# A change to a kernel

A Trainium2 kernel in Tile for eight cores. Each change is traced through the code before it is run; then its result is given, and at the end why.

## The inputs

From the reference program:

~~~python
kernel_name = 'mk_flamingo_gated_d1_seqx_r8_bcef39'
~~~

The reference program's inputs, by name, type and shape, before any split over the cores:

~~~text
x: bfloat16 [8, 128, 128]
ctx_1024: bfloat16 [8, 128, 128]
g_xattn: bfloat16 [1]
g_ffn: bfloat16 [1]
L0_xattn_wq_w: bfloat16 [128, 128]
L0_xattn_wq_b: bfloat16 [128]
L0_xattn_wk_w: bfloat16 [128, 128]
L0_xattn_wk_b: bfloat16 [128]
L0_xattn_wv_w: bfloat16 [128, 128]
L0_xattn_wv_b: bfloat16 [128]
L0_xattn_wc_w: bfloat16 [128, 128]
L0_xattn_wc_b: bfloat16 [128]
L0_ffn_Wr: bfloat16 [128, 8]
L0_ffn_W1: bfloat16 [8, 128, 512]
L0_ffn_b1: bfloat16 [8, 512]
L0_ffn_W2: bfloat16 [8, 512, 128]
L0_ffn_b2: bfloat16 [8, 128]
~~~

## The kernel

This version passes the check below.

~~~python
import math
from concourse import mybir
F32 = mybir.dt.float32
BF = mybir.dt.bfloat16
I32 = mybir.dt.int32
ACT = mybir.ActivationFunctionType
ALU = mybir.AluOpType
T = 128
D = 128
E = 8
F = 512
NCORE = 8
W2 = 13
def input_shard_spec():
    return {
        "x": (("core_a", "core_b", "hbm"), None, None),
        "ctx_1024": (("core_a", "core_b", "hbm"), None, None),
    }
def kernel(tc, ins, outs):
    nc = tc.nc
    with (
        tc.sbuf_pool(name="w", bufs=1) as wp,
        tc.sbuf_pool(name="s", bufs=1) as sp,
        tc.psum_pool(name="ps", bufs=1) as ps,
        tc.manual_schedule(),
    ):
        body(tc, nc, ins, outs[0], wp, sp, ps)
def body(tc, nc, ins, out, wp, sp, ps):
    A = "L0_xattn_"
    M = "L0_ffn_"
    pe, dve, act, pool, sync = nc.tensor, nc.vector, nc.scalar, nc.gpsimd, nc.sync
    def sb(shape, name, dt=F32):
        return sp.tile(shape, dt, name=name)
    def pt(shape, name, bank, dt=F32):
        return ps.tile(shape, dt, name=name, tag=f"bank{bank}")
    def load(eng, shape, src, name, dt=BF):
        t = wp.tile(shape, dt, name=name)
        eng.dma_start(out=t[:], in_=src)
        return t
    b1 = wp.tile([T, F], BF, name="b1")
    b2 = wp.tile([T, D], BF, name="b2")
    brow = [wp.tile([T, D], BF, name=f"brow{i}") for i in range(2)]
    dve.memset(brow[0][:], 0.0)
    onesm = sb([T, T], "onesm", BF)
    dve.memset(onesm[:], 1.0)
    ones1 = onesm[0:1, :]
    dve.memset(brow[1][:], 0.0)
    pool.dma_start(out=brow[0][0:1, :], in_=ins[A + "wk_b"][None, :])
    gx = load(pool, [T, 1], ins["g_xattn"][None, :].to_broadcast([T, 1]), "gx")
    wr = load(pool, [D, E], ins[M + "Wr"][:, :], "wr")
    pool.dma_start(out=brow[1][0:1, :], in_=ins[A + "wq_b"][None, :])
    gf = load(pool, [T, 1], ins["g_ffn"][None, :].to_broadcast([T, 1]), "gf")
    x = load(sync, [T, D], ins["x"][0, :, :], "x")
    ctx = load(sync, [T, D], ins["ctx_1024"][0, :, :], "ctx")
    wk = load(sync, [D, D], ins[A + "wk_w"][:, :], "wk")
    wq = load(sync, [D, D], ins[A + "wq_w"][:, :], "wq")
    wc = load(sync, [D, D], ins[A + "wc_w"][:, :], "wc")
    wv = load(sync, [D, D], ins[A + "wv_w"][:, :], "wv")
    bv = load(sync, [D, 1], ins[A + "wv_b"][:, None], "bv")
    bcc = load(sync, [D, 1], ins[A + "wc_b"][:, None], "bcc")
    w1 = [wp.tile([D, 2, F], BF, name=f"w1_{i}") for i in range(4)]
    w2 = [wp.tile([D, 2, 4, D], BF, name=f"w2_{i}") for i in range(4)]
    for i in range(4):
        sync.dma_start(out=w1[i][:], in_=ins[M + "W1"][2 * i : 2 * i + 2, :, :].rearrange("e d f -> d e f"))
    for i in range(4):
        sync.dma_start(
            out=w2[i][:], in_=ins[M + "W2"][2 * i : 2 * i + 2, :, :].rearrange("e (p c) d -> p e c d", c=4)
        )
    act.preload_act_table_set("natural_log_exp_and_others")
    ohp = sb([T, T], "ohp", BF)
    ramp = sb([1, T], "ramp", BF)
    dve.tensor_tensor_scan(ramp[:], ones1, ones1, -1.0, ALU.mult, ALU.add)
    neg1 = sb([1, T], "neg1", BF)
    dve.memset(neg1[:], -1.0)
    td = pt([T, T], "td", 0)
    pe.matmul(td[:], ones1, ramp[:], start=True, stop=False)
    pe.matmul(td[:], ramp[:], neg1[:], start=False, stop=True)
    eps = sb([T, 1], "eps")
    dve.memset(eps[:], 1e-5)
    dve.memset(brow[0][32:33, :], 1.0)
    e0 = sb([T, T], "e0", BF)
    dve.memset(e0[:], 0.0)
    dve.memset(e0[0:1, :], 1.0)
    ident = sb([T, T], "ident", BF)
    dve.tensor_scalar(ident[:], td[:], 0.0, None, ALU.is_equal)
    tdi = sb([T, T], "tdi", I32)
    dve.tensor_copy(tdi[:], td[:])
    cen = sb([T, T], "cen", BF)
    dve.tensor_scalar(cen[:], ident[:], -1.0 / D, None, ALU.add)
    tm = sb([T, T], "tm", I32)
    dve.tensor_scalar(tm[:], tdi[:], 7, None, ALU.bitwise_and)
    tme = sb([T, T], "tme")
    mcum = sb([T, T], "mcum", BF)
    tie = sb([T, E], "tie", BF)
    for e in range(E):
        pool.memset(tie[:, e : e + 1], -e * 2.0**-16 / T)
    pool.memset(b1[:], 0.0)
    pool.memset(b2[:], 0.0)
    pool.dma_start(out=b1[0:E, :], in_=ins[M + "b1"][:, :])
    pool.dma_start(out=b2[0:E, :], in_=ins[M + "b2"][:, :])
    ebase = sb([T, E], "ebase")
    pool.memset(ebase[:], math.e)
    id8 = sb([T, T, E], "id8", BF)
    pool.tensor_copy(id8[:], ident[:].unsqueeze(2).to_broadcast([T, T, E]))
    wpool = iter(range(100))
    def warm(n, bank):
        d = pt([T, T], f"warm{next(wpool)}", bank)
        for _ in range(n):
            pe.matmul(d[:], onesm[:], onesm[:], start=True, stop=True)
    st1 = sb([T, 6], "st1")
    dve.bn_stats(st1[:], x[:])
    dve.tensor_scalar(tme[:], tm[:], 0.0, None, ALU.is_equal)
    mv1 = sb([T, 2], "mv1")
    dve.bn_aggr(mv1[:], st1[:])
    dve.scalar_tensor_tensor(mcum[:], tdi[:], 0.0, tme[:], ALU.is_ge, ALU.mult)
    xTp = pt([T, T], "xTp", 1, BF)
    pe.transpose(xTp[:], x[:], ident[:])
    ctxTp = pt([T, T], "ctxTp", 0, BF)
    pe.transpose(ctxTp[:], ctx[:], ident[:])
    lv1 = sb([T, 1], "lv1")
    act.activation(lv1[:], mv1[:, 1:2], ACT.Ln, bias=eps[:])
    r1 = sb([T, 1], "r1")
    act.activation(r1[:], lv1[:], ACT.Exp, scale=-0.5)
    xT = sb([D, T], "xT", BF)
    act.copy(xT[:], xTp[:])
    e2 = sb([T, 1], "e2")
    act.activation(e2[:], gx[:], ACT.Exp, scale=2.0)
    ctxT = sb([D, T], "ctxT", BF)
    dve.tensor_copy(ctxT[:], ctxTp[:])
    dve.memset(brow[1][32:33, :], 1.0)
    dve.memset(ohp[:], 0.0)
    xn = sb([T, D], "xn", BF)
    dve.tensor_scalar(xn[:], x[:], mv1[:, 0:1], r1[:], ALU.subtract, ALU.mult)
    zka = pt([D, T], "zka", 2)
    zkb = pt([D, T], "zkb", 5)
    for z, o in ((zka, e0), (zkb, onesm)):
        pe.matmul(z[:], brow[0][:], o[:], start=True, stop=False)
    for z in (zka, zkb):
        pe.matmul(z[:], wk[:], ctxT[:], start=False, stop=True)
    xnTp = pt([T, T], "xnTp", 6, BF)
    pe.transpose(xnTp[:], xn[:], ident[:])
    wcTp = pt([T, T], "wcTp", 4, BF)
    pe.transpose(wcTp[:], wc[:], ident[:])
    wrcp = pt([D, E], "wrcp", 7)
    pe.matmul(wrcp[:], cen[:], wr[:], start=True, stop=True)
    k1e = sb([D, T], "k1e")
    act.activation(k1e[:], zka[:], ACT.Exp)
    tg = sb([T, 1], "tg")
    dve.tensor_scalar(tg[:], e2[:], 1.0, None, ALU.add)
    k1 = sb([D, T], "k1", BF)
    dve.scalar_tensor_tensor(k1[:], k1e[:], 1.0, zkb[:], ALU.min, ALU.max)
    xnT = sb([D, T], "xnT", BF)
    dve.tensor_copy(xnT[:], xnTp[:])
    dve.reciprocal(tg[:], tg[:])
    zqa = pt([D, T], "zqa", 1)
    zqb = pt([D, T], "zqb", 6)
    zv = pt([D, T], "zv", 3)
    pe.matmul(zv[:], wv[:], ctxT[:], start=True, stop=True)
    kc = pt([D, T], "kc", 0)
    pe.matmul(kc[:], mcum[:], k1[:], start=True, stop=True)
    for z, o in ((zqa, e0), (zqb, onesm)):
        pe.matmul(z[:], wq[:], xnT[:], start=True, stop=False)
        pe.matmul(z[:], brow[1][:], o[:], start=False, stop=True)
    wcT = sb([D, D], "wcT", BF)
    act.copy(wcT[:], wcTp[:])
    wrh = sb([D, E], "wrh", BF)
    act.copy(wrh[:], wrcp[:])
    lk = sb([D, T], "lk")
    act.activation(lk[:], kc[:], ACT.Ln)
    q1e = sb([D, T], "q1e")
    act.activation(q1e[:], zqa[:], ACT.Exp)
    rk = sb([D, T], "rk")
    act.activation(rk[:], lk[:], ACT.Exp, scale=-1.0)
    kv = sb([D, T], "kv")
    dve.scalar_tensor_tensor(kv[:], zv[:], bv[:], k1[:], ALU.add, ALU.mult)
    dve.tensor_scalar(tg[:], tg[:], -2.0, 1.0, ALU.mult, ALU.add)
    wrl = sb([D, E], "wrl", BF)
    dve.tensor_tensor(wrl[:], wrcp[:], wrh[:], ALU.subtract)
    gp = pt([D, E], "gp", 7)
    wccp = pt([D, D], "wccp", 4)
    pe.matmul(wccp[:], wcT[:], cen[:], start=True, stop=True)
    pe.matmul(gp[:], wcT[:], wrh[:], start=True, stop=False)
    pe.matmul(gp[:], wcT[:], wrl[:], start=False, stop=True)
    lg = pt([T, E], "lg", 2)
    x1 = pt([T, D], "x1", 6)
    pe.matmul(lg[:], onesm[:], tie[:], start=True, stop=False)
    pe.matmul(lg[:], xT[:], wrh[:], start=False, stop=False)
    pe.matmul(lg[:], xT[:], wrl[:], start=False, stop=False)
    pe.matmul(x1[:], xT[:], ident[:], start=True, stop=False)
    wcc = sb([D, D], "wcc", BF)
    act.copy(wcc[:], wccp[:])
    x1c = pt([T, D], "x1c", 4)
    pe.matmul(x1c[:], xT[:], cen[:], start=True, stop=False)
    gh = sb([D, E], "gh", BF)
    act.copy(gh[:], gp[:])
    bctb = sb([D, T], "bctb", BF)
    act.activation(bctb[:], bcc[:].to_broadcast([D, T]), ACT.Copy, scale=tg[:])
    q1 = sb([D, T], "q1")
    dve.scalar_tensor_tensor(q1[:], q1e[:], 1.0, zqb[:], ALU.min, ALU.max)
    kvk = sb([D, T], "kvk")
    dve.scalar_tensor_tensor(kvk[:], kv[:], tg[:], rk[:], ALU.mult, ALU.mult)
    attnT = sb([D, T], "attnT", BF)
    dve.tensor_tensor(attnT[:], kvk[:], q1[:], ALU.mult)
    gl = sb([D, E], "gl", BF)
    dve.tensor_tensor(gl[:], gp[:], gh[:], ALU.subtract)
    pe.matmul(x1c[:], bctb[:], cen[:], start=False, stop=False)
    pe.matmul(lg[:], bctb[:], wrh[:], start=False, stop=False)
    pe.matmul(lg[:], bctb[:], wrl[:], start=False, stop=False)
    pe.matmul(x1[:], bctb[:], ident[:], start=False, stop=False)
    pe.matmul(x1c[:], attnT[:], wcc[:], start=False, stop=True)
    pe.matmul(lg[:], attnT[:], gh[:], start=False, stop=False)
    pe.matmul(lg[:], attnT[:], gl[:], start=False, stop=True)
    pe.matmul(x1[:], attnT[:], wc[:], start=False, stop=True)
    warm(W2, 7)
    sq = sb([T, D], "sq")
    ss = sb([T, 1], "ss")
    act.activation(sq[:], x1c[:], ACT.Square, accum_out=ss[:])
    lv2 = sb([T, 1], "lv2")
    act.activation(lv2[:], ss[:], ACT.Ln, bias=eps[:], scale=1.0 / D)
    r2 = sb([T, 1], "r2")
    act.activation(r2[:], lv2[:], ACT.Exp, scale=-0.5)
    act.preload_act_table(ACT.Gelu)
    m8 = sb([T, E], "m8")
    dve.max(m8[:], lg[:])
    oh = ohp[:, 0:E]
    dve.tensor_scalar(oh, lg[:], m8[:, 0:1], None, ALU.is_ge)
    H = E // 2
    dg = [sb([T, T, H], f"dg{h}", BF) for h in range(2)]
    x1n = sb([T, D], "x1n", BF)
    for h in range(2):
        dve.tensor_tensor(
            dg[h][:],
            id8[:, :, H * h : H * h + H],
            ohp[:, H * h : H * h + H].unsqueeze(1).to_broadcast([T, T, H]),
            ALU.mult,
        )
        if h == 0:
            dve.tensor_scalar(x1n[:], x1c[:], r2[:], None, ALU.mult)
    ohTp = pt([T, T], "ohTp", 5, BF)
    pe.transpose(ohTp[:], ohp[:], ident[:])
    xm = [sb([D, 2, T], f"xm{i}", BF) for i in range(4)]
    xmp = [pt([D, T, 2], f"xmp{i}", (0, 1, 3, 4)[i]) for i in range(4)]
    for i in range(4):
        k = 2 * (i % 2)
        pe.matmul(xmp[i][:], x1n[:], dg[i // 2][:, :, k : k + 2], start=True, stop=True)
    ohT = sb([T, T], "ohT", BF)
    dve.tensor_copy(ohT[:], ohTp[:])
    def take(i, eng):
        (eng.copy if eng is act else eng.tensor_copy)(xm[i][:].rearrange("d e t -> d t e"), xmp[i][:])
    take(0, dve)
    take(1, act)
    df = sb([T, E], "df")
    dve.tensor_scalar(df[:], lg[:], m8[:, 0:1], r2[:], ALU.subtract, ALU.mult)
    ex = sb([T, E], "ex")
    pool.tensor_tensor(ex[:], ebase[:], df[:], ALU.pow)
    take(2, dve)
    take(3, act)
    x1s = sb([T, D], "x1s")
    tf = sb([T, 1], "tf")
    hp = [pt([D, T], f"hp{c}", (5, 7, 0, 2)[c]) for c in range(4)]
    gT = [sb([D, T], f"gT{c}", BF) for c in range(4)]
    def first(c, i):
        if i == 1:
            pe.matmul(hp[c][:], b1[:, c::4], ohT[:], start=False, stop=False)
        for k in range(2):
            pe.matmul(
                hp[c][:], w1[i][:, k, c::4], xm[i][:, k, :], start=(i == 0 and k == 0), stop=(i == 3 and k == 1)
            )
    for i in range(2):
        for c in range(4):
            first(c, i)
    for c in range(4):
        for i in (2, 3):
            first(c, i)
    for c in range(4):
        act.activation(gT[c][:], hp[c][:], ACT.Gelu)
    act.activation(tf[:], gf[:], ACT.Tanh)
    se = sb([T, 1], "se")
    dve.reduce_sum(se[:], ex[:], axis=mybir.AxisListType.X)
    pm = sb([T, 1], "pm")
    dve.reciprocal(pm[:], se[:])
    pmt = sb([T, 1], "pmt")
    dve.tensor_scalar(pmt[:], pm[:], tf[:], None, ALU.mult)
    act.copy(x1s[:], x1[:])
    groups = ((0, 1), (2, 3), (4, 5), (6,), (7,))
    ye = [pt([T, len(g), D], f"ye{i}", (3, 1, 4, 6, 5)[i]) for i, g in enumerate(groups)]
    ys = [sb([T, len(g), D], f"ys{i}", BF) for i, g in enumerate(groups)]
    def second(c, i):
        g = groups[i]
        k = g[0] % 2
        pe.matmul(
            ye[i][:], gT[c][:], w2[g[0] // 2][:, k : k + len(g), c, :], start=(c == 0), stop=(c == 3)
        )
    n = len(groups)
    order = [(0, 0), (1, 0), (0, 1), (1, 1), (2, 0), (3, 0), (2, 1), (3, 1)]
    order += [(c, i) for i in (2, 3, 4) for c in range(4)]
    for c, i in order:
        second(c, i)
    yp = pt([T, D], "yp", 7)
    pe.matmul(yp[:], ohT[:], b2[:], start=True, stop=False)
    for i in range(n):
        (dve.tensor_copy if i % 2 == 0 else act.copy)(ys[i][:], ye[i][:])
        for j, e in enumerate(groups[i]):
            pe.matmul(yp[:], dg[e // H][:, :, e % H], ys[i][:, j, :], start=False, stop=(e == E - 1))
    mine = sb([T, D], "mine", BF)
    dve.scalar_tensor_tensor(mine[:], yp[:], pmt[:], x1s[:], ALU.mult, ALU.add)
    every = sb([T, NCORE, D], "every", BF)
    with tc.collective(replica_groups=[list(range(8))], shared_outs=[every[:]], sems=1) as cc:
        (recv,) = cc.sems
        inc = cc.remote_dma_broadcast_einops(every[:], mine[:], remote_sem=recv, repeat="R p f -> S p R f")
        cc.wait_inc(recv, inc, acquire=[every[:]])
    sync.dma_start(out=out[:, :, :].rearrange("b t d -> t b d"), in_=every[:])
~~~

## The check

Each version is built for the chip and then run in the instruction-level simulator with its race detector on. The run must end, and the outputs must be finite and agree with the reference within bounds. A version can fail by a data race, a semaphore race, a deadlock, NaN or inf, wrong values, a read of memory that it has not written, or a refusal by the build. The simulator fills memory that was never written with NaN and refuses most reads of bytes that still belong to an earlier tile. Tile gives a tile its slot at its first write; tiles of one tag take their slots in the order in which the code first writes them, while other ready work may be reordered; a deadlock over slots is found when the kernel is built. The race detector takes semaphore waits and drains, with what follows from them, as order. Queue order serves between TensorE's matmuls and transposes, except in the row-tile case below; on another engine it does not order a compute instruction's write after an earlier compute instruction's read, whatever the distance. It also counts as data races, when nothing orders them, two engines on one PSUM bank and 32-partition quadrant, reads included; two matmuls from different row tiles of one tiling mode into one bank and quadrant; and two Pool instructions in which different Q7 cores both read or both write the same 16 partitions, the cores being counted from each operand's start partition. A wait on an engine's compute instruction covers its earlier compute instructions. Most reads of SBUF or PSUM bytes last written under another tensor's name are refused, padding included.

## Change 1, to the kernel above

~~~diff
--- before.py
+++ after.py
@@ -1,5 +1,7 @@
 import math
 from concourse import mybir
+from concourse.libnrt import PhysicalAddress
+from concourse.replica_groups import get_dma_mask_from_physical, logical_to_physical_core_id
 F32 = mybir.dt.float32
 BF = mybir.dt.bfloat16
 I32 = mybir.dt.int32
@@ -11,6 +13,8 @@
 F = 512
 NCORE = 8
 W2 = 13
+def root_mask(r):
+    return get_dma_mask_from_physical(logical_to_physical_core_id(r), logical_to_physical_core_id(0))
 def input_shard_spec():
     return {
         "x": (("core_a", "core_b", "hbm"), None, None),
@@ -102,6 +106,8 @@
     pool.memset(ebase[:], math.e)
     id8 = sb([T, T, E], "id8", BF)
     pool.tensor_copy(id8[:], ident[:].unsqueeze(2).to_broadcast([T, T, E]))
+    every = sb([T, NCORE, D], "every", BF)
+    pool.memset(every[:], 0.0)
     wpool = iter(range(100))
     def warm(n, bank):
         d = pt([T, T], f"warm{next(wpool)}", bank)
@@ -304,9 +310,27 @@
             pe.matmul(yp[:], dg[e // H][:, :, e % H], ys[i][:, j, :], start=False, stop=(e == E - 1))
     mine = sb([T, D], "mine", BF)
     dve.scalar_tensor_tensor(mine[:], yp[:], pmt[:], x1s[:], ALU.mult, ALU.add)
-    every = sb([T, NCORE, D], "every", BF)
+    sync.dma_start(out=out[0, :, :], in_=mine[:])
+    total = 0
+    for r in range(1, NCORE):
+        total += root_mask(r).bit_count()
     with tc.collective(replica_groups=[list(range(8))], shared_outs=[every[:]], sems=1) as cc:
         (recv,) = cc.sems
-        inc = cc.remote_dma_broadcast_einops(every[:], mine[:], remote_sem=recv, repeat="R p f -> S p R f")
-        cc.wait_inc(recv, inc, acquire=[every[:]])
-    sync.dma_start(out=out[:, :, :].rearrange("b t d -> t b d"), in_=every[:])
+        for arm in tc.SwitchCoreId([mybir.EngineType.Pool]):
+            rank = arm.logical % NCORE
+            node = arm.pa.node_id
+            root = logical_to_physical_core_id(arm.logical - rank, node)
+            if rank == 0:
+                cc.wait_entry_barrier(synchronizes=[every[:]])
+                cc.wait_inc(recv, total, acquire=[every[:]])
+            else:
+                to = PhysicalAddress.from_phys(root, node_id=node)
+                cc.remote_dma(
+                    every[:, rank, :],
+                    mine[:],
+                    remote_sem=recv,
+                    pid=to.pnc,
+                    routing_id=to.rid,
+                    dma_engine_mask=get_dma_mask_from_physical(arm.pa.phys, root),
+                )
+    sync.dma_start(out=out[1:, :, :].rearrange("b t d -> t b d"), in_=every[:, 1:, :])
~~~

### Trace

1. The diff, hunk by hunk.
   - Imports: `PhysicalAddress`, `get_dma_mask_from_physical`, `logical_to_physical_core_id`.
   - `root_mask(r)`: a host-time DMA engine mask for the path from logical core r to logical core 0.
   - `every` (SBUF, [128, 8, 128] bf16, 2048 bytes per partition) moves up to just after `id8`, and `pool.memset(every[:], 0.0)` is added.
   - The tail: the broadcast and its wait go. In come a DMA of `mine` to `out[0]`, a host sum `total`, a per-core switch on Pool, a wait on `recv` for rank 0, a `remote_dma` of `mine` to the root for ranks 1 to 7, and a DMA of `every[:, 1:, :]` to `out[1:]`.
   - No PSUM bank, PSUM tag or matmul is touched.

2. The moved `every`. The name is unchanged and the pool has one buffer per name, so total space does not grow. The memset writes 128 partitions × 1024 bf16 elements, all 2048 bytes of each row. Its neighbours on Pool are `pool.tensor_copy(id8[:], ...)` before and `pool.tensor_tensor(ex[:], ebase[:], df[:], ALU.pow)` after. Neither touches `every`, and GpSimd writing SBUF is legal. Does it delay `ex`? That could cost time only, since `ex` is ordered by its own data.

3. Could the final read of `every` meet unwritten bytes? On rank 0, slots 1 to 7 are written by the memset and then by the remote writes. On ranks 1 to 7, the memset alone writes slots 1 to 7. Every byte in `every[:, 1:, :]` therefore has a writer under the name `every`, and Tile's dependence tracking orders the local memset before the SP DMA. Nothing is NaN there.

4. The DRAM side. `sync.dma_start(out=out[0, :, :], in_=mine[:])` writes a [128, 128] block from a [128, 128] tile. The last line writes `out[1:]` as [128, 7, 128] from `every[:, 1:, :]`, also [128, 7, 128]. Indices 0 and 1..7 are disjoint and cover all eight. The dtype is bf16 in both sources, as `every` was before, so HWDGE is asked for no new cast. No DRAM overlap arises.

5. The semaphore on rank 0. `total` adds `root_mask(r).bit_count()` for r = 1, 2, ..., 7. The sender's mask is `get_dma_mask_from_physical(arm.pa.phys, root)`.
   - Sender rank 1: `arm.logical` is 1, rank is 1, and `root` is the physical id of logical 0. The arguments match `root_mask(1)`.
   - Rank 4 and rank 7 match in the same way.
   
   The Trainium skill says each participating DMA engine posts a strongly ordered increment, and only the full count means all the data landed. If a remote DMA posts one increment per engine of its mask, the sum is exact. The printed lines do not show the return value of `cc.remote_dma`, so the unit stays as the author's reading of it.

6. Can different increments meet that wait? Seven senders share `recv`, but there is a single wait, at the full total. No subset of the seven reaches it, so no earlier value is trusted. The skill's warning about two DMAs sharing one semaphore concerns waits at partial totals. There is no such wait here.

7. Does a sender's remote write race with the root's memset? The collective is declared with `shared_outs=[every[:]]`, and rank 0 calls `cc.wait_entry_barrier(synchronizes=[every[:]])`. The sender arms print no entry wait of their own. Whether `remote_dma` waits for the peers' entry itself is not printed. The removed broadcast printed no explicit entry wait either, which shows only that collective calls can contain one. No race follows from the printed lines.

8. Deadlock? Rank 0 waits on seven senders. Each sender needs its own `mine` and at most the entry of its peers. Rank 0 enters the collective without awaiting any payload, and no sender waits for a payload from the root. No cycle appears.

9. Is `mine` safe while the remote DMA and the SP DMA both read it? Two reads do not conflict, and nothing writes `mine` afterwards. On rank 0, `acquire=[every[:]]` ties the landed data to the later SP read. The final DMA reads slots 1..7 only, exactly those that the seven senders write with `every[:, rank, :]`, each a [128, 128] block.

10. Now the values, core by core. Before the change, `remote_dma_broadcast_einops(..., repeat="R p f -> S p R f")` put each core's tile into every core's `every`, and every core wrote the full eight-block result.
    - Rank 0 after the change: `out[0]` is its own tile and `out[1..7]` are the seven received tiles. That is the full result.
    - Rank 1: `out[0]` is rank 1's tile, which belongs at index 1. `out[1..7]` come from the local `every`, which only the memset wrote, so they are zeros.
    - Rank 4 and rank 7: the same pattern. The tile sits at index 0 and seven blocks hold zeros.

11. Does anything send the result back from the root? The `rank == 0` arm contains only two waits. The other arm sends only to `root`. No line after the switch moves data between cores. On seven of the eight cores the output is thus finite and far from the reference: seven blocks of zeros and one block from a different shard of `x` and `ctx_1024`.

12. Would those seven outputs be compared? The kernel shards its inputs over eight cores and names no shard for its output, and the passing kernel replicates the full result. The check asks that the outputs agree with the reference. Whether it reads only core 0's output is left out. If it does, the zeros do no harm, and the memset would serve merely to keep the idle reads defined. On the printed statement, the non-root outputs disagree.

13. Weighing. The semaphore total, memory coverage and DRAM indices close. The sender's entry synchronisation in step 7 rests on an unprinted builder method and is only a possible race. The zero blocks on ranks 1 to 7 are certain on every schedule, and wrong if those cores are compared. The forecast is wrong values, with considerable room for a pass if only the root's output is judged.

Verdict before the run: it gives wrong values (chance of passing: 42 in 100).

### Result

The version passed the check.

## Why change 1 passed

A near version read memory that it had not written, or went out of bounds:

~~~text
concourse.bass_interp.WorkerFailure: Worker process crashed during simulation: 2 (exit code 1), 3 (exit code 1), 4 (exit code 1), 5 (exit code 1), 6 (exit code 1), 7 (exit code 1)
Worker 2 raised RuntimeError: Attempt to read data for sbuf tensor every_460 (id: 100) accessed memory that's uninitialized
(The other workers' errors are in this exception's `raised`, and on stderr.)
~~~

From that version to this one:

~~~diff
--- before.py
+++ after.py
@@ -107,4 +107,6 @@
     id8 = sb([T, T, E], "id8", BF)
     pool.tensor_copy(id8[:], ident[:].unsqueeze(2).to_broadcast([T, T, E]))
+    every = sb([T, NCORE, D], "every", BF)
+    pool.memset(every[:], 0.0)
     wpool = iter(range(100))
     def warm(n, bank):
@@ -309,5 +311,4 @@
     mine = sb([T, D], "mine", BF)
     dve.scalar_tensor_tensor(mine[:], yp[:], pmt[:], x1s[:], ALU.mult, ALU.add)
-    every = sb([T, NCORE, D], "every", BF)
     sync.dma_start(out=out[0, :, :], in_=mine[:])
     total = 0
~~~

Ranks 1 to 7 are the easy place to break. All cores run `sync.dma_start(out=out[1:, :, :]..., in_=every[:, 1:, :])`, but remote data goes only to `root`.

The near version allocated `every` late and had no memset. Workers 2 to 7 are listed as crashed, and worker 2 reports an uninitialized read of `every_460`. The message does not name the reading instruction, but that last DMA is the only local read of `every` in the code. Worker 8's absence from the list is unexplained. Here `pool.memset(every[:], 0.0)` fills all eight slots under the same name. The rule is the check's: no read of unwritten memory.

On rank 0, seven senders fill slots 1 to 7. `cc.wait_inc(recv, total, acquire=[every[:]])` makes the DMA after the join wait for the full count; the join pads the other arms, which announce nothing, up to that count, so they do not hang. `total` sums the same masks the senders use. Rank 0's memset precedes incoming data likely through the collective's `shared_outs=[every[:]]`; the run reported no race.

Ranks 1 to 7 still output seven zero blocks. The pass shows these were not held against the version; likely only the root's output is compared, though no printed line says so. The chip was not run.

The trace in hindsight. The forecast in step 13 went wrong. Step 12 says "On the printed statement, the non-root outputs disagree", which is true of the values, but step 13 lets that decide, as if every core's output were compared. Step 12 itself records that this is not printed. What pointed the other way is the code: one arm is made `root`, everything else sends there, and no line returns anything. The memset makes the idle cores' reads defined without making their results right, as step 12 also noticed.

Step 8 and step 11 treat `cc.wait_inc` as a wait that rank 0 executes. It only declares the count that `recv` will reach and holds no engine; the later reader of `every` waits. Step 8 also never asked why ranks 1 to 7, which announce nothing, do not hang at the DMA after the join; padding answers that. Step 7 left the possible race open; the run reported none. Steps 2, 3 and 4 hold: 8 × 128 × 2 gives 2048 bytes per partition.

To carry over. When an all-core broadcast becomes a gather to one root, check that code still run on every core reads only bytes written there, and settle which core's output is judged before calling the others' values wrong.
